# A change to a kernel

A Trainium2 kernel in raw Bass. Each change is traced through the code before it is run; then its result is given, and at the end why.

## The inputs

From the reference program:

~~~python
kernel_name = 'mk_metaformer_d2_conv_nhwc128_r4_4540d4'
~~~

The reference program's inputs, by name, type and shape:

~~~text
x: float32 [16, 24, 24, 32]
L0_conv_Wf: float32 [32, 68]
L0_conv_bf: float32 [68]
L0_conv_k0: float32 [3, 3, 1, 32]
L0_conv_k1: float32 [5, 5, 1, 32]
L0_conv_k2: float32 [7, 7, 1, 32]
L0_conv_Wh: float32 [32, 32]
L0_conv_bh: float32 [32]
L0_conv_gamma: float32 [32]
L0_conv_beta: float32 [32]
L0_conv_Wp: float32 [32, 32]
L0_conv_bp: float32 [32]
L0_ffn_W: float32 [32, 32]
L0_ffn_V: float32 [32, 32]
L0_ffn_gamma: float32 [32]
L0_ffn_beta: float32 [32]
L1_conv_in_w: float32 [128, 32]
L1_conv_conv_w: float32 [64, 4]
L1_conv_conv_b: float32 [64]
L1_conv_x_w: float32 [34, 64]
L1_conv_dt_w: float32 [64, 2]
L1_conv_dt_b: float32 [64]
L1_conv_A_log: float32 [64, 16]
L1_conv_D: float32 [64]
L1_conv_out_w: float32 [32, 64]
L1_ffn_router_w: float32 [32, 8]
L1_ffn_router_b: float32 [8]
L1_ffn_expert_w: float32 [8, 32, 32]
L1_ffn_expert_b: float32 [8, 32]
~~~

## The kernel

This version passes the check below. Parts that the changes do not touch are left out, as marked.

~~~python
import numpy as np
import concourse.bass as bass
from concourse import mybir
from contextlib import ExitStack
B, H, W, C = 16, 24, 24, 32
L = H * W
HALF = L // 2
BLOCK = 144
BLOCKS = L // BLOCK
GROUPS = 4
J = B // GROUPS
N = J * L
LEVELS = 3
KS = [3, 5, 7]
TAP0 = [0, 9, 34]
TAPS = 83
PAD = 3
HP, WP = H + 2 * PAD, W + 2 * PAD
CHUNK = 12
CHUNKS = L // CHUNK
WARM = 40
SETS = 2
JS = J // SETS
GROUP = 4
DI, DS, DC = 64, 16, 4
T2 = B * L
DR = 2
NTILES = B * DS
BR = 3 * 2 * DS
EX = 8
BANK = 512
TOK = 128
TI = N // TOK
NT = GROUPS * TI
XT = BANK // 128
BANKS_XT = (TI + XT - 1) // XT
MAIN = [("ident", 128), ("cent", 128), ("msel", 44), ("gavg", 128), ("fw", 128), ("vt", 128),
# ... lines 38 to 40 left out
FRONT = [("wctx", 128), ("wq", 128), ("wg0", 128), ("wg1", 128), ("wg2", 128), ("wg3", 128),
         ("wh", 128), ("wp", 128), ("unit", C), ("taps", TAPS), ("bctx", 1), ("bq", 1), ("bg", 4), ("bh", 1),
         ("gamma", 1), ("beta", 1), ("bp", 1)]
def places(fields):
    at, out = 0, {}
    for name, width in fields:
        out[name] = slice(at, at + width)
        at += width
    return out, at
MAIN_AT, MAIN_W = places(MAIN)
FRONT_AT, FRONT_W = places(FRONT)
def build_program(nc, x_in, main_in, front_in, rows_in, experts_in, out):
    f32, bf16, i32 = mybir.dt.float32, mybir.dt.bfloat16, mybir.dt.int32
    ALU, ACT, AX = mybir.AluOpType, mybir.ActivationFunctionType, mybir.AxisListType
    ctx = ExitStack()
    with ctx:
        def sb(name, shape, dt=f32):
            return ctx.enter_context(nc.sbuf_tensor(name, shape, dt))[:, :]
        def sem(name):
            return ctx.enter_context(nc.semaphore(name))
        PM = sb("main_params", [128, MAIN_W])
        EWB = sb("experts", [128, GROUPS * EX * C])
        RSEL = sb("row_selectors", [128, BLOCKS * 128])
        IDLE = sb("idle", [128, BANK], bf16)
        STD = sb("std", [128, BLOCK])
        EBS = sb("expert_bias", [96, 2 * EX * C], bf16)
        ONB = sb("bf16_ones", [96, TOK], bf16)
        XCW = sb("conv_weights", [128, DC * DI])
        X = sb("residual", [128, N])
        XN = sb("normed", [128, N])
        RING = sb("ring", [128, 8 * L])
        EPS = sb("eps", [128, 3])
        SM = sb("small", [128, 128])
        WDT = sb("w_dt", [128, 128])
        FLAG = sb("flag", [1, 1], i32)
        SEL = sb("selectors", [BR, DS * 128], bf16)
        NEGI = sb("neg_ident", [BR, BR], bf16)
        BCD = nc.dram_tensor("bc_rows", (B, 2, 2, DS, L), f32, kind="Internal").ap()
        BIG = sb("big", [128, 4 * T2])
        PS = ctx.enter_context(nc.psum_tensor("banks", [128, 8, BANK], f32))
        pos = [0]
        def big(cols):
            v = BIG[:, pos[0]:pos[0] + cols]
            pos[0] += cols
            assert pos[0] <= 4 * T2
            return v
        PF = big(FRONT_W)
        DIAG = big(TAPS * C)
        CP = [big(J * HP * WP).rearrange("p (j h w) -> p j h w", j=J, h=HP) for _ in range(2)]
        XNT = big(N)
        QS = big(N)
        GLOBAL = big(N)
        ALLC, ALLT = big(N), big(N)
        MT = big(N)
        XO = big(N)
        WPG = big(128)
        ACC = big(N).rearrange("p (a j h w) -> p a j h w", a=2, j=J, w=W)
        pos[0] = 0
        WX = big(N)
        YP = big(J * (L + 1)).rearrange("p (j t) -> p j t", j=J)
        STARTS = big(J * (CHUNKS - 1)).rearrange("p (j c) -> p j c", j=J)
        DIFF = big(J * (CHUNKS - 1)).rearrange("p (j c) -> p j c", j=J)
        SDIAG = big(128)
        EBF = big(2 * EX * C)
        EBT = big(EX * C).bitcast(bf16)
        pos[0] = 0
        XC = big(T2)
        GZ = big(T2)
        DT = [big(L) for _ in range(3)]
        DDIAG = big(128)
        CT = [big(2 * L) for _ in range(5)]
        BT = [big(L) for _ in range(3)]
        DECAY = [big(L) for _ in range(3)]
        DTX = [big(L) for _ in range(2)]
        SPLIT = [big(L // 2).bitcast(bf16)[0:BR, :] for _ in range(4)]
        STAGE = [big(L)[64:128, :] for _ in range(3)]
        XNR = BIG[:, pos[0]:pos[0] + N]
        TMP = [big(L) for _ in range(2)]
        MORE = big(2 * L)
        pos[0] = 0
        LG, PR, S1, S2, RST, CNT = (big(NT * EX) for _ in range(6))
        MROW = big(2 * NT)
        PROD = [big(2 * EX * C) for _ in range(6)]
        YT = big(NT * C)
        assert pos[0] <= T2
        SQ = RING[:, 0:N]
        SLOT_PAIR = ([RING[:, 2 * i * L:2 * (i + 1) * L] for i in range(4)] + [MORE] +
                     [XN[:, 2 * i * L:2 * (i + 1) * L] for i in range(2)])
        PAIRS = len(SLOT_PAIR)
        SLOT = [t[:, i * L:(i + 1) * L] for t in SLOT_PAIR for i in range(2)]
        SLOTS = len(SLOT)
        AEXP, ANEG = SM[:, 0:DS], SM[:, DS:2 * DS]
        GSUM, GTOTAL, GGLOB, BPG = SM[:, 32:40], SM[:, 40:44], SM[:, 44:48], SM[:, 50:51]
        MV, MEX, MEXT = SM[:, 48:50], SM[:, 52:54], SM[:, 54:56]
        NVAR, SDEV, RSD, BSCALE, BSHIFT, BBIAS, NDIFF = (SM[:, 56 + i:57 + i] for i in range(7))
        STATS, SPARE = SM[:, 64:64 + 48], SM[:, 112:128]
        Y_PAIR = 3
        POOL_U = (3, 7, 11, 15)
        V_AFTER, BC_AFTER = 6, 10
        AHEAD, POOL_AHEAD = 2, 4
        PREPARED = 2
        def par(name):
            return PM[:, MAIN_AT[name]]
        def fpar(name):
            return PF[:, FRONT_AT[name]]
        def pair(p, rows=slice(0, 128)):
            return PS[rows, 2 * p:2 * p + 2, 0:HALF]
        def row(p):
            return PS[:, 2 * p:2 * p + 2, :].rearrange("p a c -> p (a c)")[:, 0:L]
        def img(t, j, rows=slice(0, 128)):
            return t[rows, j * L:(j + 1) * L].rearrange("p (a c) -> p a c", a=2)
        def pair_matmul(p, lhsT, rhs, at, rows=slice(0, 128), start=True, stop=True, again=False):
            for a in range(2):
                last = nc.tensor.matmul(PS[rows, 2 * p + a, 0:HALF], lhsT,
                                        rhs[:, bass.ds(at + a * HALF, HALF)], start=start, stop=stop,
                                        skip_group_check=again)
            return last
# ... lines 158 to 194 left out
        out_mm, x3_part, x3_set = sem("out_mm"), sem("x3_part"), sem("x3_set")
        lg_mm, lg_step, lg_sub, lg_exp, weights_set = (sem("lg_mm"), sem("lg_step"), sem("lg_sub"), sem("lg_exp"),
                                                       sem("weights_set"))
        halved = sem("halved")
# ... lines 199 to 201 left out
        LINEAR = [("turn", 0), ("turn", 1), ("q", 0), ("q", 1), ("global", 0), ("global", 1),
                  ("gate0", 0), ("gate0", 1), ("gate1", 0), ("gate1", 1), ("gate2", 0), ("gate2", 1)]
        LIN_ACT = [u for u in LINEAR if u[0] in ("turn", "q", "global")]
        LIN_DVE = [u for u in LINEAR if u not in LIN_ACT]
        LINEAR_AFTER = {(1, 0): {3 + 2 * i: LINEAR[i] for i in range(6)},
                        (2, 0): {4 + 7 * i: LINEAR[6 + i] for i in range(4)},
                        (2, 1): {14: LINEAR[10], 26: LINEAR[11]}}
        GATE_AFTER = {(2, 0): {2: (0, 0), 5: (0, 1), 8: (1, 0), 11: (1, 1)}, (2, 1): {7: (2, 0)}}
        SHARE = {(0, 0): range(1, 9, 3), (0, 1): range(1, 9, 3), (1, 0): range(1, 22, 2), (1, 1): range(1, 22, 2),
                 (2, 0): range(2, 47, 3), (2, 1): list(range(2, 47, 3)) + [47, 48]}
        DVE_TAPS = {half: list(taps) for half, taps in SHARE.items()}
        PE_TAPS = {(l, a): [t for t in range(KS[l] ** 2) if t not in taps] for (l, a), taps in DVE_TAPS.items()}
        def window(src, l, t, a, j, rows=slice(0, 128)):
            r0 = PAD + a * H // 2 + t // KS[l] - KS[l] // 2
            c0 = PAD + t % KS[l] - KS[l] // 2
            return src[rows, j, r0:r0 + H // 2, c0:c0 + W]
        def below(l, t):
            return t // KS[l] > KS[l] // 2
        def gelus(l, a):
            return 2 * l + a if l < 2 else 4 + GROUPS * a
        POOL_TILES = [n for n in range(NTILES) if n % DS in POOL_U]
        DVE_TILES = [n for n in range(NTILES) if n % DS not in POOL_U]
        USERS = []
# ... lines 225 to 230 left out
        def released(user):
            kind, i = user
            if kind == "tile":
                return i + 1
            return (i - PREPARED) * DS + (V_AFTER - 0.7 if kind == "v" else BC_AFTER + 2.0)
        HELD, PLACES, OWNER_AHEAD = [None] * 3, {}, {}
# ... lines 237 to 240 left out
        def place_of(user):
            return PLACES[user]
        def wait_place(engine, user):
            if OWNER_AHEAD[user] is None:
                return
            kind, i = OWNER_AHEAD[user]
            engine.wait_ge({"tile": scanned, "v": v_set, "bc": low_set}[kind], i + 1)
        def late(n):
            owner = OWNER_AHEAD["tile", n]
            return owner is not None and released(owner) > n - 1.6
        def wait_slot(engine, n):
            if n >= SLOTS:
                engine.wait_ge(y_added, n - SLOTS + 1)
        def image(t, i):
            return t[:, i * L:(i + 1) * L]
        QUADS = [("conv", 0), ("conv", 1), ("conv", 2), ("rows", 0), ("conv", 3), ("rows", 1),
                 ("conv", 4), ("conv", 5), ("conv", 6), ("conv", 7)] + [("z", u) for u in range(2 * J)]
        QUAD_OF = {user: k % 2 for k, user in enumerate(QUADS)}
        def first_chunk(k):
            return max(0, -(k // CHUNK))
        def at_step(t, k, shift=0, images=slice(0, J)):
            c0 = first_chunk(k)
            return t[:, images, CHUNK * c0 + k + shift:CHUNK * (CHUNKS - 1) + k + shift + 1:CHUNK]
        def images_of(h):
            return slice(h * JS, (h + 1) * JS)
        def group_bank(g, h):
            return PS[:, 4 + 2 * h + g % 2, 0:GROUP * JS * CHUNKS].rearrange("p (k j c) -> p k j c", k=GROUP, j=JS)
        def step_place(k, h):
            g, i = (k + WARM) // GROUP, (k + WARM) % GROUP
            return group_bank(g, h)[:, i, :, first_chunk(k):]
        def slow_bank(k):
            return PS[:, k % 2, 0:J * CHUNKS]
        REC_STEPS = list(range(-WARM, CHUNK))
        def half_of(t, a):
            return t.rearrange("p (b h w) -> p b h w", b=GROUPS, w=W)[:, :, a * H // 2:(a + 1) * H // 2, :]
        def inside(cp, a):
            return cp[:, :, PAD + a * H // 2:PAD + (a + 1) * H // 2, PAD:PAD + W]
        def quad(q):
            return PS[:, 4 * q:4 * q + 4, 0:HALF]
        def quad_rows(q):
            return quad(q).rearrange("p b (h w) -> p b h w", w=W)
        def halves(t, a):
            return t.rearrange("p (y c) -> p y c", y=J)[:, :, a * HALF:(a + 1) * HALF]
        def quad_bank(q):
            return lambda r: 4 * q + r
        def own(w):
            return lambda r: w[:, C * r:C * (r + 1)]
        def plain(t, a):
            return lambda rows, c: t[rows, c * L + a * HALF:c * L + (a + 1) * HALF]
        def strips(bank, weights, src, start, stop):
            for r in range(GROUPS):
                rows = slice(C * r, C * (r + 1))
                for c in range(GROUPS):
                    last = nc.tensor.matmul(PS[C * c:C * (c + 1), bank(r), 0:HALF], weights(r)[rows, :], src(rows, c),
                                            start=start, stop=stop)
            return last
        def keep_warm(times, cols=BANK, bank=2):
            for _ in range(times):
                nc.tensor.matmul(PS[:, bank, 0:cols], IDLE[:, 0:128], IDLE[:, 0:cols], start=True, stop=True)
# ... lines 300 to 331 left out
        def bring_table(function, i):
            nc.scalar.activation(SPARE[:, i:i + 1], EPS[:, 0:1], function)
        def ln_act(act, n, eps):
            bring_table(ACT.Sqrt, n)
            for a in range(2):
                act.wait_ge(ln_cent, 2 * n + a + 1)
                nc.scalar.activation(halves(SQ, a), quad(a), ACT.Square).then_inc(ln_sq, 1)
            act.wait_ge(ln_var, n + 1)
            nc.scalar.activation(STD, PS[:, 0, 0:BLOCK], ACT.Sqrt, bias=EPS[:, eps:eps + 1]).then_inc(ln_std, 1)
        def ln_dve(dve, n, dst, aside=None):
            for a in range(2):
                dve.wait_ge(ln_sq, 2 * n + a + 1)
                nc.vector.tensor_copy(halves(dst, a), quad(a)).then_inc(ln_copy, 1)
            if aside is not None:
                aside()
            dve.wait_ge(ln_std, n + 1)
            nc.vector.reciprocal(STD, STD).then_inc(ln_rstd, 1)
            dve.wait_ge(ln_copy, 2 * n + 2)
            for a in range(2):
                dve.wait_ge(ln_back, 2 * n + a + 1)
                nc.vector.tensor_tensor(halves(dst, a), halves(dst, a), quad(a), ALU.mult).then_inc(ln_out, 1)
        def tokens(t, i):
            return t[:, i:N:TI]
        YT4 = YT.rearrange("p (g i c) -> p g i c", g=GROUPS, i=TI)
        POOL_SUMS = list(range(1, 2 * TI, 3))
        def wait_sums(engine, u):
            on_pool = len([v for v in POOL_SUMS if v < u])
            if u > on_pool:
                engine.wait_ge(ex_sum, u - on_pool)
            if on_pool:
                engine.wait_ge(ex_sum_pool, on_pool)
        def add_experts(dve, u):
            i, h = u // 2, u % 2
            dve.wait_ge(ex_prod, u + 1)
            nc.vector.tensor_reduce(YT4[:, 2 * h:2 * h + 2, i, :],
                                    PROD[u % 6].rearrange("p (t e c) -> p t c e", t=2, e=EX),
                                    AX.X, ALU.add).then_inc(ex_sum, 1)
        def finish_tiles(dve, m):
            i0, i1 = XT * m, min(XT * (m + 1), TI)
            dve.wait_ge(xt_mm, m + 1)
            wait_sums(dve, 2 * i1)
            here = YT4[:, :, i0:i1, :].rearrange("p g i c -> p i g c")
            res = PS[:, m % 2, 0:(i1 - i0) * 128].rearrange("p (i g c) -> p i g c", g=GROUPS, c=C)
            nc.vector.tensor_tensor(here, here, res, ALU.add).then_inc(yt_set, 1)
# ... lines 376 to 384 left out
            def store_rows(b):
                sp.wait_ge(staged, b + 1)
                sp.dma_start(BCD[b].rearrange("w d s t -> (w d s) t"), STAGE[b % 3]).then_inc(rows_stored[b % 3], 16)
            def spread_rows(dst, b, w, s, count, loaded):
                for d in range(2):
                    rows = BCD[b, w, d, s:s + count].rearrange("s t -> (s t)")
                    sp.dma_start(dst[d * DI:(d + 1) * DI, :], rows.unsqueeze(0).to_broadcast([DI, count * L])).then_inc(loaded, 16)
            def load_b(n):
                m = POOL_TILES.index(n)
                if m >= 3:
                    sp.wait_ge(u_pool, m - 2)
                spread_rows(BT[m % 3], n // DS, 0, n % DS, 1, b_loaded[m % 3])
            def load_c(k):
                if k >= 5:
                    sp.wait_ge(weighted, k - 4)
                spread_rows(CT[k % 5], 2 * k // DS, 1, 2 * k % DS, 2, c_loaded[k % 5])
# ... lines 401 to 420 left out
        def _(pool):
# ... lines 422 to 437 left out
            def step_sizes(b):
                pool.wait_ge(sp_set, b + 1)
                nc.gpsimd.tensor_tensor(DT[b % 3], DT[b % 3], TMP[b % 2], ALU.add).then_inc(dt_set, 1)
                pool.wait_ge(dt_set, b + 1)
                pool.wait_ge(xc_set, 2 * (b // GROUPS + 1))
                if b >= 2:
                    pool.wait_ge(u_dve, (b - 1) * (DS - len(POOL_U)))
                    pool.wait_ge(u_pool, (b - 1) * len(POOL_U))
                nc.gpsimd.tensor_tensor(DTX[b % 2], DT[b % 3], image(XC, b), ALU.mult).then_inc(dtx_set, 1)
            def inputs_on_pool(n):
                m = POOL_TILES.index(n)
                pool.wait_ge(b_loaded[m % 3], 32 * (m // 3 + 1))
                pool.wait_ge(dtx_set, n // DS + 1)
                wait_slot(pool, n)
                nc.gpsimd.tensor_tensor(SLOT[n % SLOTS], BT[m % 3], DTX[n // DS % 2], ALU.mult).then_inc(u_pool, 1)
            def weigh(k):
                pool.wait_ge(scanned, 2 * k + 2)
                pool.wait_ge(c_loaded[k % 5], 32 * (k // 5 + 1))
                slots = SLOT_PAIR[k % PAIRS]
                nc.gpsimd.tensor_tensor(slots, slots, CT[k % 5], ALU.mult).then_inc(weighted, 1)
# ... lines 458 to 465 left out
            for k, u in enumerate(POOL_SUMS):
                i, h = u // 2, u % 2
                halves = PROD[u % 6].rearrange("p (t r) -> p t r", t=2)
                pool.wait_ge(ex_prod, u + 1)
                for n, width in enumerate((4 * C, 2 * C)):
# ... lines 471 to 484 left out
            def linear_out(u):
                kind, a = u
                act.wait_ge(lin_mm, LINEAR.index(u) + 1)
                dst = {"turn": XNT, "q": QS, "global": GLOBAL}[kind]
                bias = {"turn": 0.0, "q": fpar("bq"), "global": fpar("bg")[:, LEVELS:LEVELS + 1]}[kind]
                nc.scalar.activation(half_of(dst, a), quad_rows(1), ACT.Identity, bias=bias).then_inc(lin_act, 1)
# ... lines 491 to 535 left out
            def four(t, j, a):
                return t[:, j * N // J * GROUPS:(j + 1) * N // J * GROUPS].rearrange("p (g c) -> p g c", g=GROUPS)[:, :, a * HALF:(a + 1) * HALF]
            def step_inputs(b, p):
                act.wait_ge(v_mm, b + 1)
                if b >= 3:
                    act.wait_ge(dtx_set, b - 2)
                nc.scalar.activation(img(DT[b % 3], 0), pair(p), ACT.Identity, bias=par("dtb")).then_inc(v_set, 1)
            def stage_rows(b, p):
                act.wait_ge(bc_mm, b + 1)
                if b >= 3:
                    act.wait_ge(rows_stored[b % 3], 16 * (b // 3))
                nc.scalar.activation(img(STAGE[b % 3], 0, slice(0, 64)), pair(p, slice(64, 128)), ACT.Copy).then_inc(staged, 1)
                if b >= 4:
                    act.wait_ge(u_dve, (b - 3) * (DS - len(POOL_U)))
                nc.scalar.activation(img(SPLIT[b % 4], 0, slice(0, 96)), pair(p, slice(0, 96)), ACT.Copy).then_inc(high_set, 1)
            def middle(b, p):
                act.wait_ge(rest_mm, b + 1)
                nc.scalar.activation(img(SPLIT[b % 4], 0, slice(0, 64)), pair(p, slice(0, 64)), ACT.Copy).then_inc(middle_set, 1)
            def low(b, p):
                act.wait_ge(last_mm, b + 1)
                nc.scalar.activation(img(SPLIT[b % 4], 0, slice(0, 32)), pair(p, slice(0, 32)), ACT.Copy).then_inc(low_set, 1)
            def conv_out(u):
                act.wait_ge(conv_mm, u + 1)
                nc.scalar.activation(four(XC, u // 2, u % 2), quad(QUAD_OF[("conv", u)]), ACT.Silu, bias=par("convb")).then_inc(xc_set, 1)
            def z_out(u):
                act.wait_ge(z_mm, u + 1)
                nc.scalar.activation(four(GZ, u // 2, u % 2), quad(QUAD_OF[("z", u)]), ACT.Silu).then_inc(z_set, 1)
# ... lines 563 to 626 left out
        def _(dve):
# ... lines 628 to 663 left out
                            dve.wait_ge(gelu_set, 2 * l)
                        tap = fpar("taps")[:, TAP0[l] + t:TAP0[l] + t + 1]
                        for j in range(J):
                            if k == 0:
                                nc.vector.tensor_scalar(ACC[:, a, j], window(src, l, t, a, j), tap, None,
                                                        ALU.mult).then_inc(tap_dve, 1)
                            else:
                                dve.wait_ge(tap_dve, done - J + 1)
                                nc.vector.scalar_tensor_tensor(out=ACC[:, a, j], in0=window(src, l, t, a, j), scalar=tap,
                                                               in1=ACC[:, a, j], op0=ALU.mult, op1=ALU.add).then_inc(tap_dve, 1)
                            done += 1
                        g = GATE_AFTER.get((l, a), {}).get(k)
                        if g is not None:
                            gate(*g)
            nc.vector.tensor_scalar(WPG, fpar("wp"), fpar("gamma"), None, ALU.mult).then_inc(wpg_set, 1)
            gate(2, 1)
            dve.wait_ge(glob_set, 1)
            dve.wait_ge(lin_act, len(LIN_ACT))
            dve.wait_ge(half_added, 2 * GROUPS)
            for j in range(J):
                here = slice(j * L, (j + 1) * L)
                nc.vector.scalar_tensor_tensor(out=ALLC[:, here], in0=GLOBAL[:, here], scalar=GGLOB[:, j:j + 1],
                                               in1=ALLC[:, here], op0=ALU.mult, op1=ALU.add).then_inc(glob_added, 1)
            dve.wait_ge(mod_mm, 1)
            for a in range(2):
                nc.vector.scalar_tensor_tensor(out=halves(XO, a), in0=quad(a), scalar=fpar("bh"), in1=halves(QS, a),
                                               op0=ALU.add, op1=ALU.mult).then_inc(xo_set, 1)
            def proj_bias():
                dve.wait_ge(bp_mm, 1)
                nc.vector.tensor_tensor(BPG, PS[:, 1, 0:1], fpar("bp"), ALU.add).then_inc(bp_set, 1)
            ln_dve(dve, 1, XN, proj_bias)
            dve.wait_ge(bp_set, 1)
            for a in range(2):
                dve.wait_ge(proj_mm, a + 1)
                nc.vector.scalar_tensor_tensor(out=halves(X, a), in0=quad(a), scalar=BPG, in1=halves(X, a),
                                               op0=ALU.add, op1=ALU.add).then_inc(x1_set, 1)
            ln_dve(dve, 2, XN)
            nc.vector.memset(YP[:, :, 0:1], 0.0).then_inc(y_zero, 1)
            nc.vector.memset(at_step(YP, -WARM), 0.0).then_inc(y_zero, 1)
            for i in range(2 * J):
                dve.wait_ge(wx_mm, i // J + 1)
                nc.vector.bn_stats(STATS[:, 6 * i:6 * i + 6], PS[:, i, 0:HALF]).then_inc(stats_set, 1)
            dve.wait_ge(stats_set, 2 * J)
            steps = [0]
            def step(ins):
                steps[0] += 1
                ins.then_inc(bn_step, 1)
                dve.wait_ge(bn_step, steps[0])
            step(nc.vector.bn_aggr(MV, STATS))
            step(nc.vector.tensor_copy(MEX[:, 0:1], MV[:, 0:1]))
            step(nc.vector.scalar_tensor_tensor(out=MEX[:, 1:2], in0=MV[:, 0:1], scalar=MV[:, 0:1], in1=MV[:, 1:2],
                                                op0=ALU.mult, op1=ALU.add))
            dve.wait_ge(stats_mm, 1)
            mean = MEXT[:, 0:1]
            step(nc.vector.tensor_copy(MEXT, PS[:, 0, 0:2]))
            nc.vector.scalar_tensor_tensor(out=NVAR, in0=mean, scalar=mean, in1=MEXT[:, 1:2],
                                           op0=ALU.mult, op1=ALU.subtract).then_inc(var_set, 1)
            dve.wait_ge(sdev_set, 1)
            step(nc.vector.reciprocal(RSD, SDEV))
            step(nc.vector.tensor_tensor(BSCALE, RSD, par("fgam"), ALU.mult))
            step(nc.vector.scalar_tensor_tensor(out=BSHIFT, in0=mean, scalar=BSCALE, in1=par("fbet"),
                                                op0=ALU.mult, op1=ALU.subtract))
            def drive_group(g):
                q, r = -((GROUP * g - WARM) // CHUNK), (GROUP * g - WARM) % CHUNK
                c0 = max(0, q)
                for h in range(SETS):
                    if g >= 2:
                        dve.wait_ge(rec_y[h], GROUP * (g - 1))
                    dve.wait_ge(wx_set, 2)
                    wx = WX.rearrange("p (j c k) -> p j c k", j=J, k=CHUNK)[:, images_of(h), c0 - q:CHUNKS - q, r:r + GROUP]
                    nc.vector.tensor_scalar(group_bank(g, h)[:, :, :, c0:].rearrange("p k j c -> p j c k"), wx, BSCALE, BSHIFT,
                                            ALU.mult, ALU.subtract).then_inc(driven[h], 1)
            dve.wait_ge(banks_open, 1)
            for g in range(2):
                drive_group(g)
            nc.vector.tensor_scalar(SDIAG, par("ident"), BSCALE, None, ALU.mult).then_inc(sdiag_set, 1)
            nc.vector.tensor_scalar(BBIAS, BSHIFT, -1.0, None, ALU.mult).then_inc(sdiag_set, 1)
            nc.vector.memset(ONB, 1.0).then_inc(eb_step, 1)
            n_eb = [1]
            def estep(ins):
                n_eb[0] += 1
                ins.then_inc(eb_step, 1)
                dve.wait_ge(eb_step, n_eb[0])
            eb = par("eb")
            estep(nc.vector.tensor_copy(EBS[0:96, :], eb[0:96, :]))
            estep(nc.vector.tensor_tensor(EBF[0:96, :], eb[0:96, :], EBS[0:96, :], ALU.subtract))
            estep(nc.vector.tensor_copy(EBT[0:96, :], EBF[0:96, :]))
            estep(nc.vector.tensor_copy(EBS[32:64, :], EBF[32:64, :]))
            estep(nc.vector.tensor_tensor(EBF[0:96, :], EBF[0:96, :], EBT[0:96, :], ALU.subtract))
            nc.vector.tensor_copy(EBS[64:96, :], EBF[64:96, :]).then_inc(eb_set, 1)
            drive_group(2)
            dve.wait_ge(main_loaded, 16)
            nc.vector.tensor_tensor(XCW.rearrange("p (k d) -> p k d", k=DC), par("convw").rearrange("p (k d) -> p k d", k=DC),
                                    par("inwx").unsqueeze(1).to_broadcast([128, DC, DI]), ALU.mult).then_inc(xcw_set, 1)
            nc.vector.tensor_copy(SEL.rearrange("p (k c) -> p k c", c=DI),
                                  par("bsel")[0:BR, :].unsqueeze(2).to_broadcast([BR, 2 * DS, DI])).then_inc(sel_set, 1)
            drive_group(3)
            nc.vector.tensor_scalar(NEGI[:, :], par("ident")[0:BR, 0:BR], -1.0, None, ALU.mult).then_inc(sel_set, 1)
            nc.vector.tensor_scalar(DDIAG, par("ident"), par("dvec"), None, ALU.mult).then_inc(sel_set, 1)
            dve.wait_ge(wdt_mm, 1)
            nc.vector.tensor_copy(WDT[:, :], PS[:, 1, 0:128]).then_inc(wdt_set, 1)
            for g in range(4, len(REC_STEPS) // GROUP):
                if g == WARM // GROUP + 2:
                    for h in range(SETS):
                        dve.wait_ge(rec_y[h], WARM)
                    nc.vector.tensor_copy(STARTS, YP[:, :, CHUNK:L:CHUNK]).then_inc(starts_saved, 1)
                drive_group(g)
            dve.wait_ge(starts_saved, 1)
            for h in range(SETS):
                dve.wait_ge(rec_y[h], len(REC_STEPS))
            nc.vector.tensor_tensor(DIFF, YP[:, :, CHUNK:L:CHUNK], STARTS, ALU.not_equal).then_inc(diff_step, 1)
            dve.wait_ge(diff_step, 1)
            nc.vector.tensor_reduce(NDIFF, DIFF, AX.XY, ALU.max).then_inc(ndiff_set, 1)
            dve.wait_ge(count_mm, 1)
            nc.vector.tensor_scalar(FLAG[0:1, 0:1], PS[0:1, 0, 0:1], 1.0, None, ALU.min).then_inc(flag_set, 1)
            dve.wait_ge(rec_done, 1)
            for a in range(2):
                nc.vector.tensor_tensor(halves(X, a), halves(X, a), YP[:, :, 1 + a * HALF:1 + (a + 1) * HALF],
                                        ALU.add).then_inc(x2_set, 1)
            ln_dve(dve, 3, XN)
            dve.wait_ge(aexp_set, 1)
            nc.vector.tensor_scalar(ANEG, AEXP, -1.0, None, ALU.mult).then_inc(a_set, 1)
            def inputs_on_dve(n):
                m = DVE_TILES.index(n)
                dve.wait_ge(b_spread, m + 1)
                dve.wait_ge(dtx_set, n // DS + 1)
                u = row(place_of(("tile", n)))
                nc.vector.tensor_tensor(u, u, DTX[n // DS % 2], ALU.mult).then_inc(u_dve, 1)
            def scan(n):
                dve.wait_ge(decay_set, n + 1)
                slot, place = SLOT[n % SLOTS], row(place_of(("tile", n)))
                if n in POOL_TILES:
                    dve.wait_ge(u_pool, POOL_TILES.index(n) + 1)
                    nc.vector.tensor_tensor_scan(slot, place, slot, 0.0, ALU.mult, ALU.add).then_inc(scanned, 1)
                else:
                    m = DVE_TILES.index(n)
                    dve.wait_ge(u_dve, m + 1)
                    wait_slot(dve, n)
                    nc.vector.tensor_tensor_scan(slot, DECAY[m % 3], place, 0.0, ALU.mult, ALU.add).then_inc(scanned, 1)
            def gate_image(b):
                dve.wait_ge(y_added, DS * (b + 1))
                dve.wait_ge(z_set, 2 * (b // GROUPS + 1))
                nc.vector.tensor_tensor(img(GZ, b), img(GZ, b), pair(Y_PAIR), ALU.mult).then_inc(gated_y, 1)
            for n in range(-AHEAD, NTILES):
                if n == 10:
                    dve.wait_ge(z_mm, 2 * J)
                if n >= 0:
                    scan(n)
                for m in (n + 1, n + 2):
                    if m in DVE_TILES and m - (1 if late(m) else 2) == n:
                        inputs_on_dve(m)
                if n >= DS and n % DS == 5:
                    gate_image(n // DS - 1)
            gate_image(B - 1)
            for j in range(J):
                for d in range(2):
                    p = 2 * (j % 2) + d
                    dve.wait_ge(out_mm, 2 * j + d + 1)
                    if d == 1:
                        dve.wait_ge(x3_part, j + 1)
                    nc.vector.tensor_tensor(img(X, j), pair(p), img(X, j), ALU.add).then_inc(x3_set if d else x3_part, 1)
            ln_dve(dve, 4, XN)
            n_lg = [0]
            def lstep(ins):
                n_lg[0] += 1
                ins.then_inc(lg_step, 1)
                dve.wait_ge(lg_step, n_lg[0])
            def t3(t):
                return t.rearrange("p (n e) -> p n e", e=EX)
            def over(t):
                return t.unsqueeze(2).to_broadcast([TOK, NT, EX])
            m = MROW[:, 0:NT]
            lstep(nc.vector.memset(RST, 1.0))
            lstep(nc.vector.memset(t3(RST)[:, :, 0:1], 0.0))
            dve.wait_ge(lg_mm, 1)
            rb = par("rb").unsqueeze(1).to_broadcast([TOK, NT // 2, EX])
            for h in range(2):
                lstep(nc.vector.tensor_tensor(t3(LG)[:, h * NT // 2:(h + 1) * NT // 2, :],
                                              PS[:, h, 0:NT // 2 * EX].rearrange("p (n e) -> p n e", e=EX), rb, ALU.add))
            lstep(nc.vector.tensor_reduce(m, t3(LG), AX.X, ALU.max))
            nc.vector.tensor_tensor(t3(LG), t3(LG), over(m), ALU.subtract).then_inc(lg_sub, 1)
            dve.wait_ge(lg_exp, 1)
            lstep(nc.vector.tensor_reduce(m, t3(LG), AX.X, ALU.add))
            lstep(nc.vector.reciprocal(m, m))
            lstep(nc.vector.tensor_tensor(t3(PR), t3(LG), over(m), ALU.mult))
            def first_largest(probs, sel, best):
                lstep(nc.vector.tensor_reduce(best, t3(probs), AX.X, ALU.max))
                lstep(nc.vector.tensor_tensor(t3(sel), t3(probs), over(best), ALU.is_equal))
                lstep(nc.vector.tensor_tensor_scan(CNT, RST, sel, 0.0, ALU.mult, ALU.add))
                lstep(nc.vector.scalar_tensor_tensor(out=sel, in0=CNT, scalar=1.0, in1=sel,
                                                     op0=ALU.is_equal, op1=ALU.mult))
            first_largest(PR, S1, m)
            m2 = MROW[:, NT:2 * NT]
            lstep(nc.vector.scalar_tensor_tensor(out=LG, in0=S1, scalar=-2.0, in1=PR,
                                                 op0=ALU.mult, op1=ALU.add))
            first_largest(LG, S2, m2)
            lstep(nc.vector.tensor_tensor(S1, S1, S2, ALU.add))
            lstep(nc.vector.tensor_tensor(S1, S1, PR, ALU.mult))
            lstep(nc.vector.tensor_tensor(m, m, m2, ALU.add))
            lstep(nc.vector.reciprocal(m, m))
            nc.vector.tensor_tensor(t3(PR), t3(S1), over(m), ALU.mult).then_inc(weights_set, 1)
            dve.wait_ge(weights_set, 1)
            for u in range(2 * TI):
                i, h = u // 2, u % 2
                dve.wait_ge(ex_mm, u + 1)
                if u >= 6:
                    wait_sums(dve, u - 5)
                n = GROUPS * i + 2 * h
                wts = t3(PR)[:, n:n + 2, :].unsqueeze(3).to_broadcast([TOK, 2, EX, C])
                nc.vector.tensor_tensor(PROD[u % 6].rearrange("p (t e c) -> p t e c", t=2, e=EX),
                                        PS[:, 2 + u % 6, :].rearrange("p (t e c) -> p t e c", t=2, e=EX),
                                        wts, ALU.mult).then_inc(ex_prod, 1)
                if u >= 1 and u - 1 not in POOL_SUMS:
                    add_experts(dve, u - 1)
                if i >= 1 and i % XT == 1 and h == 1 and i > 1:
                    finish_tiles(dve, i // XT - 1)
            add_experts(dve, 2 * TI - 1)
            finish_tiles(dve, BANKS_XT - 1)
        @block.tensor
        def _(pe):
            pe.wait_ge(consts_set, 1)
            keep_warm(12)
            pe.wait_ge(first_loaded, 16)
            ln_pe(pe, 0, X, lambda a: pe.wait_ge(x_loaded[a], 16))
            pe.wait_ge(front_loaded, 16)
            pe.wait_ge(main_loaded, 16)
            for a in range(2):
                pe.wait_ge(ln_out, a + 1)
                strips(quad_bank(a), own(fpar("wctx")), plain(XN, a), True, True).then_inc(ctx_mm, 1)
            def linear(u, q):
                kind, a = u
                k = LINEAR.index(u)
                src = XN if kind in ("turn", "gate1") else XNT
                if src is XNT:
                    pe.wait_ge(lin_act, 2)
                if k >= 1:
                    before = LINEAR[k - 1]
                    if before in LIN_ACT:
                        pe.wait_ge(lin_act, LIN_ACT.index(before) + 1)
                    else:
                        pe.wait_ge(gated, GROUPS * (LIN_DVE.index(before) + 1))
                w = {"turn": par("ident"), "q": fpar("wq"), "global": fpar("wg3"), "gate0": fpar("wg0"),
                     "gate1": fpar("wg1"), "gate2": fpar("wg2")}[kind]
                strips(quad_bank(q), own(w), plain(src, a), True, True).then_inc(lin_mm, 1)
            pe.wait_ge(ctx_act, 1)
            summed = 0
            for l in range(LEVELS):
                src = CP[l % 2]
                pe.wait_ge(diag_made, l + 1)
                if l >= 1:
                    pe.wait_ge(gelu_set, 2 * l - 1)
                for a in range(2):
                    if (l, a) == (1, 1):
                        pe.wait_ge(lin_act, len(LIN_ACT))
                    if (l, a) == (2, 1):
                        pe.wait_ge(gated, 4 * GROUPS)
                    for i, t in enumerate(PE_TAPS[l, a]):
                        if a == 0 and below(l, t) and not below(l, PE_TAPS[l, a][i - 1]):
                            if l == 0:
                                pe.wait_ge(ctx_dve, 1)
                            else:
                                pe.wait_ge(gelu_set, 2 * l)
                        n = TAP0[l] + t
                        strips(quad_bank(a), lambda r: DIAG[:, n * C:(n + 1) * C],
                               lambda rows, c: window(src, l, t, a, c, rows), i == 0, False)
                        u = LINEAR_AFTER.get((l, a), {}).get(i)
                        if u is not None:
                            if u == ("gate2", 0):
                                pe.wait_ge(gelu_set, 4 + GROUPS)
                            if a == 0:
                                pe.wait_ge(gelu_set, 2 * l)
                            linear(u, 1 - a)
                    summed += J * len(DVE_TAPS[l, a])
                    pe.wait_ge(tap_dve, summed)
                    strips(quad_bank(a), own(par("ident")), lambda rows, c: ACC[rows, a, c], False, True).then_inc(tap_mm, 1)
            pe.wait_ge(gelu_set, 4 + 2 * GROUPS)
            pe.wait_ge(gated, 6 * GROUPS)
            for a in range(2):
                strips(quad_bank(a), own(fpar("wh")), plain(ALLT, a), True, False)
            for j in range(J):
                pe.wait_ge(glob_added, j + 1)
                for a in range(2):
                    last = nc.tensor.matmul(PS[:, 4 * a + j, 0:HALF], fpar("wh"),
                                            ALLC[:, j * L + a * HALF:j * L + (a + 1) * HALF], start=False, stop=True)
            last.then_inc(mod_mm, 1)
            def proj_bias():
                nc.tensor.matmul(PS[:, 1, 0:1], fpar("wp"), fpar("beta"), start=True, stop=True).then_inc(bp_mm, 1)
            ln_pe(pe, 1, XO, lambda a: pe.wait_ge(xo_set, a + 1), turn=True, aside=proj_bias)
            pe.wait_ge(wpg_set, 1)
            for a in range(2):
                pe.wait_ge(ln_out, 2 * 1 + a + 1)
                strips(quad_bank(a), own(WPG), plain(XN, a), True, True).then_inc(proj_mm, 1)
            ln_pe(pe, 2, X, lambda a: pe.wait_ge(x1_set, a + 1), turn=True)
            for a in range(2):
                pe.wait_ge(ln_out, 2 * 2 + a + 1)
                strips(quad_bank(a), own(par("fw")), plain(XN, a), True, True).then_inc(wx_mm, 1)
            pe.wait_ge(wx_set, 1)
            nc.tensor.matmul(PS[:, 1, 0:128], par("xwd")[0:4, :], par("dtw")[0:4, :], start=True, stop=True).then_inc(wdt_mm, 1)
            keep_warm(4)
            pe.wait_ge(bn_step, 3)
            nc.tensor.matmul(PS[:, 0, 0:2], par("gavg"), MEX, start=True, stop=True).then_inc(stats_mm, 1)
            pe.wait_ge(wx_set, 2)
            for bank in range(4, 4 + 2 * SETS):
                last = nc.tensor.matmul(PS[:, bank, :], IDLE[:, 0:128], IDLE, start=True, stop=True)
            last.then_inc(banks_open, 1)
            pe.wait_ge(y_zero, 2)
            keep_warm(4)
            for q, k in enumerate(REC_STEPS):
                for h in range(SETS):
                    if q % GROUP == 0:
                        pe.wait_ge(driven[h], q // GROUP + 1)
                    if q >= 1:
                        pe.wait_ge(rec_y[h], q)
                    nc.tensor.matmul(step_place(k, h), par("vt"), at_step(YP, k, 0, images_of(h)), start=False, stop=True,
                                     skip_group_check=True).then_inc(rec_mm[h], 1)
                    keep_warm(1, 128)
            pe.wait_ge(ndiff_set, 1)
            nc.tensor.matmul(PS[0:1, 0, 0:1], NDIFF, par("ones"), start=True, stop=True).then_inc(count_mm, 1)
            pe.wait_ge(flag_set, 1)
            moved = pe.value_load(FLAG[0:1, 0:1], min_val=0, max_val=1)
            with pe.If(moved == 1):
                pe.wait_ge(sdiag_set, 2)
                with pe.Fori(0, CHUNKS - 1) as p:
                    for k in range(CHUNK):
                        pe.wait_ge(slow_y, p * CHUNK + (k + 1))
                        nc.tensor.matmul(slow_bank(k), SDIAG, at_step(WX.rearrange("p (j t) -> p j t", j=J), k),
                                         start=True, stop=False)
                        nc.tensor.matmul(slow_bank(k), par("vt"), at_step(YP, k), start=False, stop=True).then_inc(slow_mm, 1)
            ln_pe(pe, 3, X, lambda a: pe.wait_ge(x2_set, a + 1))
            pe.wait_ge(ln_out, 2 * 3 + 2)
            pe.wait_ge(xcw_set, 1)
            def conv_unit(u):
                q, j, a = QUAD_OF[("conv", u)], u // 2, u % 2
                pe.wait_ge(turned, J + j + 1)
                for k in reversed(range(DC)):
                    first = max(a * HALF, DC - 1 - k)
                    rhs = slice(j * L + first - (DC - 1) + k, j * L + (a + 1) * HALF - (DC - 1) + k)
                    for d, src in enumerate((XN, XNR)):
                        for g in range(GROUPS):
                            c = slice(C * g, C * (g + 1))
                            last = nc.tensor.matmul(PS[d * DI:(d + 1) * DI, 4 * q + g, first - a * HALF:HALF],
                                                    XCW[c, k * DI:(k + 1) * DI], src[c, rhs],
                                                    start=k == DC - 1, stop=k == 0)
                last.then_inc(conv_mm, 1)
            def z_unit(u):
                q, at = QUAD_OF[("z", u)], u * HALF
                for d, src in enumerate((XN, XNR)):
                    for g in range(GROUPS):
                        c = slice(C * g, C * (g + 1))
                        last = nc.tensor.matmul(PS[d * DI:(d + 1) * DI, 4 * q + g, 0:HALF], par("inwz")[c, :],
                                                src[c, at:at + HALF], start=True, stop=True)
                last.then_inc(z_mm, 1)
            def v_rows(b, p):
                pair_matmul(p, WDT, XC, b * L).then_inc(v_mm, 1)
            def bc_rows(b, p):
                pair_matmul(p, par("bcw"), XC, b * L).then_inc(bc_mm, 1)
            def take_high(b, p):
                pe.wait_ge(high_set, b + 1)
                pair_matmul(p, NEGI[:, 0:64], SPLIT[b % 4], 0, slice(0, 64), start=False, again=True).then_inc(rest_mm, 1)
            def take_middle(b, p):
                pe.wait_ge(middle_set, b + 1)
                pair_matmul(p, NEGI[:, 0:32], SPLIT[b % 4], 0, slice(0, 32), start=False, again=True).then_inc(last_mm, 1)
            pe.wait_ge(wdt_set, 1)
            pe.wait_ge(sel_set, 3)
            for k, user in enumerate(QUADS):
                if k >= 2:
                    kind, i = QUADS[k - 2]
                    pe.wait_ge({"conv": xc_set, "z": z_set, "rows": low_set}[kind], i + 1)
                kind, i = user
                if kind == "conv":
                    conv_unit(i)
                elif kind == "z":
                    z_unit(i)
                else:
                    pe.wait_ge(xc_set, 2)
                    v_rows(i, 2 * QUAD_OF[user])
                    bc_rows(i, 2 * QUAD_OF[user] + 1)
                if k >= 1 and QUADS[k - 1][0] == "rows":
                    b = QUADS[k - 1][1]
                    take_high(b, 2 * QUAD_OF[QUADS[k - 1]] + 1)
                    take_middle(b, 2 * QUAD_OF[QUADS[k - 1]] + 1)
            pe.wait_ge(z_set, 2 * J)
            def spread_b(n):
                b, s = n // DS, n % DS
                place = place_of(("tile", n))
                wait_place(pe, ("tile", n))
                if s == 0:
                    pe.wait_ge(low_set, b + 1)
                lhsT = SEL[:, s * 128:(s + 1) * 128]
                nc.tensor.matmul(PS[:, 2 * place, :], lhsT, SPLIT[b % 4][:, 0:BANK], start=True, stop=True)
                nc.tensor.matmul(PS[:, 2 * place + 1, 0:L - BANK], lhsT, SPLIT[b % 4][:, BANK:L],
                                 start=True, stop=True).then_inc(b_spread, 1)
            def add_state(n):
                b, s = n // DS, n % DS
                if s == 0:
                    if b >= 1:
                        pe.wait_ge(gated_y, b)
                    pair_matmul(Y_PAIR, DDIAG, XC, b * L, stop=False)
                pe.wait_ge(weighted, n // 2 + 1)
                pair_matmul(Y_PAIR, par("ident"), SLOT[n % SLOTS], 0, start=False, stop=s == DS - 1).then_inc(y_added, 1)
            ADDS = [[-6],[-5],[-4],[-3],[-2],[-1],[0],[1],[2],[3],[4],[5],[6],[7],[8],[9]]
            for n in range(-AHEAD, NTILES + 6):
                m = n + AHEAD
                b = m // DS + PREPARED
                adds = [n // DS * DS + s for s in ADDS[n % DS] if n >= 0 and 0 <= n // DS * DS + s < NTILES]
                if b < B and m % DS == V_AFTER:
                    wait_place(pe, ("v", b))
                    v_rows(b, place_of(("v", b)))
                if b < B and m % DS == BC_AFTER:
                    wait_place(pe, ("bc", b))
                    bc_rows(b, place_of(("bc", b)))
                if m in DVE_TILES and not late(m):
                    spread_b(m)
                for s in adds:
                    add_state(s)
                if m in DVE_TILES and late(m):
                    spread_b(m)
                if b < B and m % DS == BC_AFTER + 1:
                    take_high(b, place_of(("bc", b)))
                if b < B and m % DS == BC_AFTER + 2:
                    take_middle(b, place_of(("bc", b)))
            for j in range(J):
                pe.wait_ge(gated_y, B if j == 1 else GROUPS * (j + 1))
                if j >= 2:
                    pe.wait_ge(x3_set, j - 1)
                for d in range(2):
                    p, r = 2 * (j % 2) + d, slice(d * DI, (d + 1) * DI)
                    for a in range(2):
                        for g in range(GROUPS):
                            y = GZ[r, (GROUPS * j + g) * L:(GROUPS * j + g + 1) * L]
                            if d == 1:
                                y = y[:, ::-1]
                            last = nc.tensor.matmul(PS[C * g:C * (g + 1), 2 * p + a, 0:HALF], par("outw")[r, :],
                                                    y[:, a * HALF:(a + 1) * HALF], start=True, stop=True)
                    last.then_inc(out_mm, 1)
            ln_pe(pe, 4, X, lambda a: pe.wait_ge(x3_set, J))
            pe.wait_ge(ln_out, 2 * 4 + 2)
            for i in range(TI):
                last = nc.tensor.matmul(PS[:, i // (TI // 2), i % (TI // 2) * GROUPS * EX:(i % (TI // 2) + 1) * GROUPS * EX],
                                        tokens(XN, i), par("rw"), start=True, stop=True)
            last.then_inc(lg_mm, 1)
            pe.wait_ge(eb_set, 1)
            pe.wait_ge(experts_loaded, 16)
            pe.wait_ge(lg_step, 4)
            for i in range(TI):
                if i % XT == 0:
                    m = i // XT
                    if m >= 2:
                        pe.wait_ge(yt_set, m - 1)
                    for k in range(i, min(i + XT, TI)):
                        last = nc.tensor.matmul(PS[:, m % 2, (k - i) * 128:(k - i + 1) * 128], tokens(X, k),
                                                par("ident"), start=True, stop=True)
                    last.then_inc(xt_mm, 1)
                for h in range(2):
                    u = 2 * i + h
                    if u >= 6:
                        pe.wait_ge(ex_prod, u - 5)
                    nc.tensor.matmul(PS[:, 2 + u % 6, :], tokens(XN, i), EWB[:, h * 2 * EX * C:(h + 1) * 2 * EX * C],
                                     start=True, stop=False)
                    nc.tensor.matmul(PS[:, 2 + u % 6, :], ONB, EBS, start=False, stop=True).then_inc(ex_mm, 1)
def lay_out(inputs):
    a = {k: np.asarray(v) for k, v in inputs.items()}
    f = np.float32
    x = np.ascontiguousarray(a["x"].reshape(GROUPS, J, L, C).transpose(0, 3, 1, 2)).reshape(128, N)
    def blocks(w, times=GROUPS):
        r, c = w.shape
        o = np.zeros((times * r, times * c), f)
        for i in range(times):
            o[i * r:(i + 1) * r, i * c:(i + 1) * c] = w
        return o
    def down(w, times=GROUPS):
        return np.tile(w.reshape(w.shape[0], -1), (times, 1))
    main, front = np.zeros((128, MAIN_W), f), np.zeros((128, FRONT_W), f)
    def put(name, w):
        where = MAIN_AT if name in MAIN_AT else FRONT_AT
        (main if name in MAIN_AT else front)[0:w.shape[0], where[name]] = w
    eye, one = np.eye(128, dtype=f), blocks(np.full((C, C), 1.0 / C, f))
    put("ident", eye)
    put("cent", eye - one)
    msel = np.zeros((GROUPS, C, 44), f)
    for g in range(GROUPS):
        msel[g, :, 12 + g] = 1.0 / C
    put("msel", msel.reshape(128, 44))
    rows = np.zeros((J, 2 * BLOCKS, GROUPS, BLOCKS, GROUPS, C), f)
    for q in range(BLOCKS):
        for g in range(GROUPS):
            rows[:, q, g, q, g, :] = 1.0
    rows = rows.reshape(128, BLOCKS * 128)
    put("gavg", np.tile(np.eye(C, dtype=f) / GROUPS, (GROUPS, GROUPS)))
    put("ones", np.ones((128, 1), f))
    wf, bf = a["L0_conv_Wf"], a["L0_conv_bf"]
    put("wq", blocks(wf[:, 0:C]))
    put("wctx", blocks(wf[:, C:2 * C]))
    for l in range(LEVELS + 1):
        put(f"wg{l}", blocks(np.tile(wf[:, 2 * C + l:2 * C + l + 1], (1, C))))
    put("bq", down(bf[0:C]))
    put("bctx", down(bf[C:2 * C]))
    put("bg", np.tile(bf[2 * C:].reshape(1, -1), (128, 1)))
    put("wh", blocks(a["L0_conv_Wh"]))
    put("wp", blocks(a["L0_conv_Wp"]))
    put("unit", np.tile(np.eye(C, dtype=f), (GROUPS, 1)))
    put("taps", np.concatenate([down(a[f"L0_conv_k{l}"].reshape(-1, C).T) for l in range(LEVELS)], 1))
    for name, key in (("bh", "bh"), ("gamma", "gamma"), ("beta", "beta"), ("bp", "bp")):
        put(name, down(a["L0_conv_" + key]))
    put("fw", blocks(a["L0_ffn_W"].T))
    put("vt", blocks(a["L0_ffn_V"].T))
    put("fgam", down(a["L0_ffn_gamma"]))
    put("fbet", down(a["L0_ffn_beta"]))
    iw, xw = a["L1_conv_in_w"], a["L1_conv_x_w"]
    put("inwx", np.tile(iw[0:DI].T, (GROUPS, 1)))
    put("inwz", np.tile(iw[DI:].T, (GROUPS, 1)))
    put("convw", np.tile(a["L1_conv_conv_w"].T.reshape(1, DC * DI), (128, 1)))
    put("xwd", blocks(xw[0:DR], 2))
    put("dtw", blocks(a["L1_conv_dt_w"].T, 2))
    bcw = np.zeros((2, DI, 4, 2, DS), f)
    for d in range(2):
        for part in range(4):
            w = 1 if part == 3 else 0
            bcw[d, :, part, d] = xw[DR + w * DS:DR + (w + 1) * DS].T
    put("bcw", bcw.reshape(128, 128))
    bsel = np.zeros((3, 2, DS, DS, 2), f)
    for d in range(2):
        for i in range(DS):
            bsel[:, d, i, i, d] = 1.0
    put("bsel", bsel.reshape(BR, 2 * DS))
    put("outw", down(a["L1_conv_out_w"].T, 2))
    put("convb", down(a["L1_conv_conv_b"], 2))
    put("dvec", down(a["L1_conv_D"], 2))
    put("dtb", down(a["L1_conv_dt_b"], 2))
    put("alog", down(a["L1_conv_A_log"], 2))
    put("rw", blocks(a["L1_ffn_router_w"]))
    put("rb", np.tile(a["L1_ffn_router_b"].reshape(1, EX), (128, 1)))
    experts = blocks(np.ascontiguousarray(a["L1_ffn_expert_w"].transpose(1, 0, 2)).reshape(C, EX * C))
    eb = np.zeros((96, 2 * EX * C), f)
    eb[0:96:32] = np.tile(a["L1_ffn_expert_b"].reshape(1, EX * C), (1, 2))
    put("eb", eb)
    return {"x_in": x, "main_in": main, "front_in": front, "rows_in": rows, "experts_in": experts}
def kernel(**inputs):
    import concourse.bacc as bacc
    from concourse.bass_utils import run_bass_kernel_spmd
    nc = bacc.Bacc("TRN2", target_bir_lowering=False, num_devices=1)
    arrays = lay_out(inputs)
    args = [nc.dram_tensor(name, a.shape, mybir.dt.float32, kind="ExternalInput").ap() for name, a in arrays.items()]
    out = nc.dram_tensor("out", (B * L, C), mybir.dt.float32, kind="ExternalOutput").ap()
    build_program(nc, *args, out)
    r = run_bass_kernel_spmd(nc, [arrays], core_ids=[0])
    return r.results[0]["out"].reshape(B, H, W, C)
~~~

## The check

Each version is built for the chip and then run in the instruction-level simulator with its race detector on. The run must end, and the outputs must be finite and agree with the reference within bounds. A version can fail by a data race, a semaphore race, a deadlock, NaN or inf, wrong values, a read of memory that it has not written, or a refusal by the build. The simulator fills memory that was never written with NaN and refuses most reads of bytes that still belong to an earlier tile. The race detector takes semaphore waits and drains, with what follows from them, as order. Queue order serves between TensorE's matmuls and transposes, except in the row-tile case below; on another engine it does not order a compute instruction's write after an earlier compute instruction's read, whatever the distance. It also counts as data races, when nothing orders them, two engines on one PSUM bank and 32-partition quadrant, reads included; two matmuls from different row tiles of one tiling mode into one bank and quadrant; and two Pool instructions in which different Q7 cores both read or both write the same 16 partitions, the cores being counted from each operand's start partition. A wait on an engine's compute instruction covers its earlier compute instructions. Most reads of SBUF or PSUM bytes last written under another tensor's name are refused, padding included.

## Change 1, to the kernel above

~~~diff
--- before.py
+++ after.py
@@ -836,6 +836,8 @@
             lstep(nc.vector.memset(RST, 1.0))
             lstep(nc.vector.memset(t3(RST)[:, :, 0:1], 0.0))
             dve.wait_ge(lg_mm, 1)
+            lstep(nc.vector.transpose(PROD[0][:,0:288], PS[:, 0, 0:288]))
+            lstep(nc.vector.transpose(PROD[1][:,0:192], PROD[0][:,0:192]))
             rb = par("rb").unsqueeze(1).to_broadcast([TOK, NT // 2, EX])
             for h in range(2):
                 lstep(nc.vector.tensor_tensor(t3(LG)[:, h * NT // 2:(h + 1) * NT // 2, :],
~~~

### Trace

1. The diff has one hunk, in the vector block after `dve.wait_ge(lg_mm, 1)`. It adds two `lstep(nc.vector.transpose(...))` calls.
   - The first reads `PS[:, 0, 0:288]` and writes `PROD[0][:,0:288]`.
   - The second reads `PROD[0][:,0:192]` and writes `PROD[1][:,0:192]`.
   - Each call passes through `lstep`, so each also increments `lg_step` by 1 and waits on it.

2. Shapes. `N` is 4*576 = 2304, so `TI` = 18 and `NT` = 72. Each logits bank holds `NT // 2 * EX` = 288 columns. PE writes bank 0 for i = 0..8 at 32 columns each, which is 288. The first transpose therefore reads only written columns, and 288 = 9*32 and 192 = 6*32 are whole 32-blocks on 128 partitions. The Trainium skill's VectorE page gives a DVE transpose that works in 32×32 blocks. VectorE may read PSUM at fp32, and the output lies in SBUF. The printed lines show nothing the build would refuse.

3. Do the `PROD` bytes still belong to someone? `LG` to `CNT` take 6*576 = 3456 columns of `BIG` and `MROW` takes 144, so `PROD[0]` starts at 3600 and `PROD[1]` at 4112. Both lie in the old `XC` (9216 columns). The last readers of `XC` are the `DDIAG` matmuls and Pool's `DTX` products. The final `gate_image(B - 1)` waits `y_added` at 16*16 = 256, which follows the last matmul on `XC`, and the scans already consumed the `DTX` results. Existing `RST` memsets rely on the same waits. All names are views of the tensor "big". This closes.

4. Does the second transpose read bytes that the first has finished writing? `lstep` increments and then runs `dve.wait_ge(lg_step, n_lg[0])`, so the first is complete. The later products into `PROD[0]` and `PROD[1]` come behind many more such waits. This closes as well.

5. The new count on `lg_step`. Formerly:
   - memset of `RST`: 1
   - memset of its zero column: 2
   - `LG` half h=0, from bank 0: 3
   - `LG` half h=1, from bank 1: 4

   With the change:
   - memsets: 1, 2
   - first transpose: 3
   - second transpose: 4
   - h=0: 5
   - h=1: 6

   DVE's own waits use `n_lg[0]` and shift with it.

6. Who else waits on this semaphore with a literal? PE does: `pe.wait_ge(lg_step, 4)`, placed before the loop that transposes `X` into PSUM. The diff leaves the 4 alone. At 4 both `LG` reads used to be complete; now 4 means only that the second transpose is complete.

7. What does PE do after that wait? The earlier waits, `eb_set` 1 and `experts_loaded` 16, concern old events: the bias work precedes the recurrence groups, while the expert load is issued in unseen lines. At i = 0, m = 0, so `m >= 2` is false and no further wait applies. Four matmuls write `PS[:, 0, 0:512]` on all partitions, with `start=True`.

8. What does DVE do at the same value? Released by `lg_step` 4, it issues the h=0 `tensor_tensor` reading `PS[:, 0, 0:288]`. PE's writes to bank 0 and this read are ordered by neither side: PE waits only for the value 4, and DVE has only `lg_mm` 1, which precedes the new PE writes. They share the bank, all four quadrants and columns 0..287. The PSUM page of the Trainium skill describes a TensorE write beside a VectorE read in one bank and quadrant as a collision, with no arbitration.

9. Is bank 1 also exposed? PE writes it at i = 4, m = 1. Before that, at i = 3 with u = 6, `pe.wait_ge(ex_prod, 1)` holds PE, and `ex_prod` comes only after `weights_set`, well past the h=1 read. Bank 1 closes. Banks 2..7 get expert matmuls for u = 0..5, which no logits read touches.

10. Could another order cover bank 0? The next DVE-to-PE signal that PE awaits is `ex_prod` or `yt_set`, both after the bank 0 matmuls. `xt_mm` is waited by DVE in `finish_tiles`, much later. Nothing covers it.

11. Is there a hang or a semaphore race? Only `lstep` in the printed DVE code increments `lg_step`, in sequence, and its value reaches every printed wait. No cycle appears. The logits could also come out as rows of `X`, which would give wrong values, but that depends on timing.

12. Forecast: the unordered PE write and DVE read of PSUM bank 0 follow from the stale threshold 4 on every schedule, so a data race is met first. Wrong values rank second.

Verdict before the run: it fails with a data race (chance of passing: 3 in 100).

### Result

The version failed with a data race.

~~~text
PsumBankConflict: PSUM bank conflict (core 0): PE WRITE(banks) and the earlier DVE READ(banks) both use PSUM bank 0, partitions 0-31, and nothing orders them: the earlier instruction is DVE instruction #855 and engine PE is only synchronized with DVE instructions through #854.
Prior Instruction I-5136 : DVE TensorTensor wait:S[lg_step]>=4 out=[dt.float32@big_set:[[36864, 128], [1, 288]]] in=[dt.float32@banks_set:[[4096, 128], [1, 288]], dt.float32@main_params_set+1548:[[2090, 128], [0, 36], [1, 8]]] op=AluOpType.add  update:S[lg_step]++1
Current Instruction I-10360 :  PE Matmult wait:S[lg_step]>=4 out=[dt.float32@banks_set:[[4096, 128], [1, 128]]] in=[dt.float32@main_params_set:[[2090, 128], [1, 128]], dt.float32@residual_set:[[2304, 128], [18, 128]]] start_tensor_calc=True stop_tensor_calc=True tile_size=(128, 128) tile_position=(0, 0) 
~~~

## Trying a fix

Steps 6 to 8 found this fault. The PE Matmult that waits `lg_step` >= 4 is synchronized with DVE only through #854; DVE #855, the `LG` add reading bank 0, is still open. PE's literal must count both added `lstep` calls: 4 + 2 = 6.

~~~diff
--- before.py
+++ after.py
@@ -1107,5 +1107,5 @@
             pe.wait_ge(eb_set, 1)
             pe.wait_ge(experts_loaded, 16)
-            pe.wait_ge(lg_step, 4)
+            pe.wait_ge(lg_step, 6)
             for i in range(TI):
                 if i % XT == 0:
~~~

Count 6 is reached only when both `LG` adds have read banks 0 and 1, and the transposes are then complete too. DVE reaches 6 without needing anything behind this PE wait, so no deadlock arises. The remaining risks are a literal wait on `lg_step` in left-out lines and an objection to the transposes that the first error hid; both seem small. Chance of passing: 94 in 100.

The patched version passed the check.

The pass confirms that count 6 closes the race and that the forecast's two fears, a left-out literal wait on `lg_step` and an objection to the transposes, did not come true in the check; the patched version was not run on a chip. The patch cures the fault and keeps both transposes. The overlap it gives up is PE's start before both `LG` adds, which the kernel before the change did not allow either.

## Why change 1 failed

Before the change, the two `RST` memsets and the two logits adds made up the count of 4, so PE's literal meant that both PSUM reads had finished. The deciding rule is the check's, and the Trainium skill's PSUM page agrees: a TensorE write beside a VectorE read on one bank and quadrant is not arbitrated; where they overlap it raises `PSUM_COLLISION` and the reader mostly gets wrong data. A chip is therefore exposed too; not run.

The trace in hindsight. Steps 5 to 8 decided it. Steps 5, 6 and 8 hold, and so does step 7 apart from the side remark named below. The other counts hold when recomputed: 288 columns, `PROD[0]` at column 3600 and `PROD[1]` at 4112, and bank 1 first rewritten at i = 4 behind `ex_prod`.

One side remark in step 7 is false: the bias work does not precede all the recurrence groups, since `drive_group(0)` and `drive_group(1)` come before it and `drive_group(2)` after it. The bias work is still long past by the logits, so the conclusion stands.

The pass of the patched version settles, for the check, the legality of the transposes (step 2) and the reuse of the old `XC` bytes (step 3). Wrong values from a mistimed read (step 11) were not shown by a run; the patched version orders that read before the write. Step 7's remark on the expert load rested on left-out lines, but nothing depended on it.

To carry over. When an added instruction increments a semaphore that another engine waits on with a literal count, recount which instruction now reaches that value and whether every access that the wait used to cover is still covered by it.
